# A change to a kernel

A Trainium2 kernel in Tile for eight cores. Each change is traced through the code before it is run; then its result is given, and at the end why.

## The inputs

From the reference program:

~~~python
kernel_name = 'mk_vit_tower_d1_tok_img1024_r4_7b8331'
~~~

The reference program's inputs, by name, type and shape, before any split over the cores:

~~~text
x: bfloat16 [8, 512, 256, 4]
L0_tok_weight: bfloat16 [256, 4]
L0_tok_weighted_sum: bfloat16 [256, 256]
L0_attn_qkv_w: bfloat16 [768, 256]
L0_attn_qkv_b: bfloat16 [768]
L0_attn_out_w: bfloat16 [256, 256]
L0_attn_out_b: bfloat16 [256]
L0_ffn_Wg: bfloat16 [256, 8]
L0_ffn_bg: bfloat16 [8]
L0_ffn_W1: bfloat16 [8, 256, 1024]
L0_ffn_b1: bfloat16 [8, 1024]
L0_ffn_W2: bfloat16 [8, 1024, 256]
L0_ffn_b2: bfloat16 [8, 256]
~~~

## The kernel

This version passes the check below.

~~~python
import numpy as np
from contextlib import ExitStack
from concourse import mybir, bass
from concourse.masks import make_identity
FP = mybir.dt.float32
FR = mybir.dt.float32r
BF = mybir.dt.bfloat16
I32 = mybir.dt.int32
AF = mybir.ActivationFunctionType
OP = mybir.AluOpType
AX = mybir.AxisListType
ET = mybir.EngineType
P = 128
S, D, H, HD, E, HID = 512, 256, 16, 16, 8, 1024
NT = S // P
SHUF = [HD] * 32
def input_shard_spec():
    return {"x": (("core_a", "core_b", "hbm"), None, None, None)}
def rope_tables():
    pos = np.arange(S, dtype=np.float32)
    freqs = np.arange(HD // 2, dtype=np.float32)
    inv = (1.0 / np.power(np.float32(2500.0), freqs / np.float32(HD // 2))).astype(np.float32)
    th = pos[:, None] * inv[None, :]
    c = np.repeat(np.cos(th), 2, axis=1)
    s = np.repeat(np.sin(th), 2, axis=1)
    s[:, 0::2] *= -1.0
    tab = np.stack([c, s], axis=1).astype(np.float32)
    return np.ascontiguousarray(tab.reshape(NT, P, 2 * HD).transpose(1, 0, 2))
class Buf:
    def __init__(self, key, make):
        self.key, self.make, self.users, self.slot, self.t = key, make, 0, None, None
class Op:
    def __init__(self, eng, fn, deps, use, cls):
        self.eng = eng
        self.fn, self.deps, self.use, self.cls = fn, deps, use, cls
        self.succ, self.nd, self.ready, self.path = [], 0, 0.0, 0.0
class Graph:
    LAT = 110.0
    def __init__(self, slots, filler=None, filler_cls=0):
        self.ops, self.slots, self.filler, self.filler_cls = [], slots, filler, filler_cls
    def op(self, eng, fn, deps=(), use=(), cls=0):
        o = Op(eng, fn, [d for d in deps if d is not None], list(use), cls)
        for b in o.use:
            b.users += 1
        self.ops.append(o)
        return o
    def at(self, ns):
        o = Op({}, None, [], [], 0)
        o.ready = ns
        self.ops.append(o)
        return o
    def emit(self):
        for o in self.ops:
            o.nd = len(o.deps)
            for d in o.deps:
                d.succ.append(o)
        for o in reversed(self.ops):
            tail = max((s.path for s in o.succ), default=0.0)
            o.path = tail + (min(o.eng.values()) if o.eng else 0.0) + self.LAT
        free = {k: list(range(n)) for k, n in self.slots.items()}
        busy = {}
        events = []
        avail = []
        def done(o, t):
            for s in o.succ:
                s.nd -= 1
                s.ready = max(s.ready, t + self.LAT)
                if s.nd == 0:
                    avail.append(s)
        for o in self.ops:
            if not o.eng:
                done(o, o.ready)
            elif o.nd == 0 and not o.deps:
                avail.append(o)
        now, left = 0.0, sum(1 for o in self.ops if o.eng)
        running = []
        nfill = sum(1 for o in self.ops if o.eng and o.cls >= self.filler_cls)
        while left:
            progress = True
            while progress:
                progress = False
                cand = [o for o in avail if o.ready <= now]
                cand.sort(key=lambda o: (-o.cls, -o.path))
                for o in cand:
                    engs = [e for e in o.eng if busy.get(e, 0.0) <= now]
                    if not engs:
                        continue
                    new = [b for b in o.use if b.slot is None]
                    need = {}
                    for b in new:
                        need[b.key] = need.get(b.key, 0) + 1
                    if any(len(free[k]) < n for k, n in need.items()):
                        continue
                    e = min(engs, key=lambda q: o.eng[q])
                    for b in new:
                        b.slot = free[b.key].pop(0)
                    for b in new:
                        b.t = b.make(b.slot)
                    o.fn(e)
                    busy[e] = now + o.eng[e]
                    running.append((now + o.eng[e], o))
                    avail.remove(o)
                    left -= 1
                    nfill -= o.cls >= self.filler_cls
                    progress = True
            nxt = [t for t, _ in running] + [o.ready for o in avail if o.ready > now]
            assert nxt, "no operation can start"
            if self.filler and nfill and busy.get("PE", 0.0) <= now and min(nxt) - now > 20:
                self.filler()
                busy["PE"] = now + 215
            now = min(nxt + [b for b in busy.values() if b > now])
            for r in [r for r in running if r[0] <= now]:
                running.remove(r)
                o = r[1]
                for b in o.use:
                    b.users -= 1
                    if b.users == 0:
                        free[b.key].append(b.slot)
                done(o, r[0])
        return now
def kernel(tc, ins, outs):
    nc = tc.nc
    x = ins["x"]
    out = outs[0]
    pe, dve, act, pool_e, sp = nc.tensor, nc.vector, nc.scalar, nc.gpsimd, nc.sync
    with ExitStack() as ctx:
        const = ctx.enter_context(tc.sbuf_pool(name="const", bufs=1))
        big = ctx.enter_context(tc.sbuf_pool(name="big", bufs=1))
        ps = ctx.enter_context(tc.psum_pool(name="ps", bufs=1))
        stx = ExitStack()
        stp = stx.enter_context(tc.sbuf_pool(name="stp", bufs=1))
        ctx.enter_context(tc.manual_schedule(engines={ET.PE, ET.Activation, ET.DVE, ET.Pool}))
        def bank(key, shape, dt, base=0):
            return Buf(key, lambda s: ps.tile(shape, dt, tag=f"b{base + s}", name=f"b{base + s}", bufs=1))
        def sbuf(pool, key, shape, dt):
            return Buf(key, lambda s: pool.tile(shape, dt, tag=f"{key}_{s}", name=f"{key}_{s}", bufs=1))
        def cp(e, o, i):
            if e == "ACT":
                act.copy(out=o, in_=i)
            elif e == "DVE":
                dve.tensor_copy(o, i)
            else:
                pool_e.tensor_copy(o, i)
        ident = const.tile([P, P], BF, name="ident")
        make_identity(nc, ident[:])
        act.preload_act_table_set("natural_log_exp_and_others")
        ws_nat = stp.tile([P, 2, D], BF, name="ws_nat")
        wbc = stp.tile([P, D, 4], BF, name="wbc")
        xs = [stp.tile([P, 1024], BF, name=f"x{t}") for t in range(NT)]
        qkvw_nat = stp.tile([P, 6, D], BF, name="qkvw_nat")
        tabs = stp.tile([P, NT, 2 * HD], FP, name="tabs")
        qkvb = stp.tile([P, 768], BF, name="qkvb")
        def load_x(t):
            sp.dma_start(out=xs[t][:], in_=x[0, t * P:(t + 1) * P, :, :].rearrange("p i d -> p (i d)"))
        sp.dma_start(out=ws_nat[:], in_=ins["L0_tok_weighted_sum"][:].rearrange("(h p) i -> p h i", p=P))
        act.dma_start(out=wbc[:].rearrange("p o d -> p (o d)"),
                      in_=ins["L0_tok_weight"][:].rearrange("o d -> (o d)").unsqueeze(0).to_broadcast([P, 4 * D]))
        load_x(0)
        act.dma_start(out=qkvw_nat[:], in_=ins["L0_attn_qkv_w"][:].rearrange("(c p) d -> p c d", p=P))
        load_x(1)
        act.dma_start(out=tabs[:], in_=nc.inline_tensor(rope_tables(), name="rope_tab")[:, :, :])
        load_x(2)
        act.dma_start(out=qkvb[:], in_=ins["L0_attn_qkv_b"][:].unsqueeze(0).to_broadcast([P, 768]))
        load_x(3)
        w1s, w2s = [], []
        for e in range(E):
            w1 = big.tile([P, 2, HID], BF, name=f"w1_{e}")
            sp.dma_start(out=w1[:], in_=ins["L0_ffn_W1"][e].rearrange("(k p) h -> p k h", p=P))
            w2 = big.tile([P, 8, D], BF, name=f"w2_{e}")
            sp.dma_start(out=w2[:], in_=ins["L0_ffn_W2"][e].rearrange("(k p) d -> p k d", p=P))
            w1s.append(w1)
            w2s.append(w2)
        qT = big.tile([P, 4, S], BF, name="qT")
        kT = big.tile([P, 4, S], BF, name="kT")
        vv = big.tile([P, NT, H, 32], BF, name="vv")
        h_sb = big.tile([P, NT, D], FP, name="h_sb")
        onT = big.tile([P, 4, S], FR, name="onT")
        x2T = big.tile([P, 2, S], BF, name="x2T")
        wts = big.tile([P, NT, E], FP, name="wts")
        acc = big.tile([P, NT, D], FP, name="acc")
        eps = const.tile([P, 1], FP, name="eps")
        dve.memset(eps[:], 1e-5)
        warm_in = const.tile([P, 512], BF, name="warm_in")
        dve.memset(warm_in[:], 0.0)
        rsc = stp.tile([P, 2 * H], FP, name="rsc")
        pool_e.memset(rsc[:, 0:H], 0.25 * 1024.0)
        pool_e.memset(rsc[:, H:2 * H], 1024.0)
        pads = [stp.tile([P, 2 * H, 32], BF, name=f"pad{i}") for i in range(NT)]
        chk = stp.tile([P, NT, 2 * H], FP, name="chk")
        wsT = stp.tile([P, 2, D], BF, name="wsT")
        weff = stp.tile([P, 4, 2, D], FR, name="weff")
        qkvT = stp.tile([P, 2, 768], BF, name="qkvT")
        outw_nat = const.tile([P, 2, D], BF, name="outw_nat")
        outb_nat = const.tile([P, 2], BF, name="outb_nat")
        wg = const.tile([P, 2, E], BF, name="wg")
        bgb = const.tile([P, E], BF, name="bgb")
        b1_nat = const.tile([64, P], BF, name="b1_nat")
        b2p = const.tile([P, D], BF, name="b2p")
        wpads = [const.tile([P, P], BF, name=f"wpad{t}") for t in range(NT)]
        ident_r = const.tile([P, P], FR, name="ident_r")
        outw_pad = const.tile([P, 2, H, 32], BF, name="outw_pad")
        outwT = const.tile([P, 4, D], FR, name="outwT")
        wgr = const.tile([P, 2, E], FR, name="wgr")
        b1T = const.tile([P, 64], FP, name="b1T")
        bad = const.tile([1, 1], I32, name="bad")
        G = Graph({"p": 7, "xT": 4, "xn": 2, "xnT": 2, "sq": 2, "ra": 2, "rb": 2, "sm": 12}, lambda: filler(), -99)
        CK = 1.9
        fill_b = ps.tile([P, 512], FP, tag="b7", name="b7", bufs=1)
        def filler():
            pe.matmul(fill_b[:], lhsT=warm_in[:, 0:P], rhs=warm_in[:], start=True, stop=True)
        def pbank(shape, dt):
            return bank("p", shape, dt)
        t_ws, t_w, t_qw, t_tab, t_qb = G.at(2400), G.at(3300), G.at(5000), G.at(6000), G.at(7300)
        t_x = [G.at(v) for v in (4000, 5900, 6900, 8100)]
        t_pool = G.at(11000)
        def pool_op(ns, f, deps=(), cls=0):
            return G.op({"POOL": ns}, lambda e: f(), deps, (), cls)
        def mk_pad(i):
            pool_e.memset(pads[i][:], 0.0)
            pool_e.memset(pads[i][:, 0:H, HD:HD + 1], -0.25)
            pool_e.memset(pads[i][:, H:2 * H, HD:HD + 2], 1.0)
        o_pads = [pool_op(1140, lambda i=i: mk_pad(i), cls=9 - i) for i in range(2)]
        o_pads += [pool_op(1140, lambda i=i: mk_pad(i), cls=6 - i) for i in range(2, 4)]
        o_vv = pool_op(1740, lambda: pool_e.memset(vv[:], 1.0), cls=5)
        def pool_dma(f):
            with nc.allow_non_contiguous_dma(reason="small constants"):
                f()
        def late_loads():
            pool_dma(lambda: (
                pool_e.dma_start(out=outw_nat[:], in_=ins["L0_attn_out_w"][:].rearrange("(c p) d -> p c d", p=P)),
                pool_e.dma_start(out=outb_nat[:], in_=ins["L0_attn_out_b"][:].rearrange("(c p) -> p c", p=P)),
                pool_e.dma_start(out=b1_nat[:], in_=ins["L0_ffn_b1"][:].rearrange("e (h p) -> (e h) p", p=P))))
        def late_loads2():
            pool_e.memset(b2p[:], 0.0)
            pool_e.dma_start(out=wg[:], in_=ins["L0_ffn_Wg"][:].rearrange("(k p) e -> p k e", p=P))
            pool_e.dma_start(out=bgb[:], in_=ins["L0_ffn_bg"][:].unsqueeze(0).to_broadcast([P, E]))
            pool_e.dma_start(out=b2p[0:E, :], in_=ins["L0_ffn_b2"][:])
        o_ll = pool_op(1800, late_loads, cls=3)
        o_ll2 = pool_op(1800, late_loads2, cls=2)
        def late_sets():
            pool_e.memset(outw_pad[:], 0.0)
            for t in range(NT):
                pool_e.memset(wpads[t][:], 0.0)
        o_ls = pool_op(1400, late_sets, cls=-1)
        t_ll = G.at(24000)
        def late_pool():
            pool_e.tensor_copy(outw_pad[:, :, :, 0:HD], outw_nat[:].rearrange("p c (h d) -> p c h d", d=HD))
            pool_e.tensor_copy(outw_pad[:, :, 0, HD], outb_nat[:])
        o_lp = pool_op(700, late_pool, [o_ls, o_ll, t_ll], cls=-1)
        wsb = pbank([P, 2, D], BF)
        def f_ws(e):
            for ih in range(2):
                for oh in range(2):
                    pe.transpose(wsb.t[:, ih, oh * P:(oh + 1) * P], ws_nat[:, oh, ih * P:(ih + 1) * P], ident[:])
        o_ws = G.op({"PE": 430}, f_ws, [t_ws], [wsb], cls=9)
        o_wsT = G.op({"ACT": 478, "DVE": 331}, lambda e: cp(e, wsT[:], wsb.t[:]), [o_ws], [wsb], cls=9)
        def f_weff(e, d):
            eng = dve if e == "DVE" else pool_e
            eng.tensor_tensor(weff[:, d, :, :], wsT[:], wbc[:, :, d].unsqueeze(1).to_broadcast([P, 2, D]), op=OP.mult)
        o_weff = [G.op({"DVE": 602} if d < 2 else {"POOL": 1220}, lambda e, d=d: f_weff(e, d), [o_wsT, t_w], cls=8)
                  for d in range(4)]
        o_qkvT = []
        for k in range(2):
            b = pbank([P, 768], BF)
            def f_qt(e, k=k, b=b):
                for c in range(6):
                    pe.transpose(b.t[:, c * P:(c + 1) * P], qkvw_nat[:, c, k * P:(k + 1) * P], ident[:])
            o = G.op({"PE": 768 / CK}, f_qt, [t_qw], [b])
            o_qkvT.append(G.op({"ACT": 691, "DVE": 470}, lambda e, k=k, b=b: cp(e, qkvT[:, k, :], b.t[:]), [o], [b]))
        def ln(src_fn, deps, use, cls=0, g=None, bn_cost=540):
            g = g or G
            b6 = sbuf(smp[0], "sm", [P, 10], FP)
            def f_bn(e):
                dve.bn_stats(b6.t[:, 0:6], src_fn())
                dve.bn_aggr(b6.t[:, 6:8], b6.t[:, 0:6])
            def f_rs(e):
                act.activation(b6.t[:, 8:9], b6.t[:, 7:8], AF.Ln, bias=eps[:])
                act.activation(b6.t[:, 8:9], b6.t[:, 8:9], AF.Exp, scale=-0.5)
            o1 = g.op({"DVE": bn_cost}, f_bn, deps, list(use) + [b6], cls)
            o2 = g.op({"ACT": 430}, f_rs, [o1], [b6], cls)
            return b6, o2
        smp = [stp]
        o_h, o_v, o_qT, o_kT, o_chk = [], [], [], [], []
        for t in range(NT):
            c = 4 - t
            xb, hb = pbank([P, 8, P], BF), pbank([P, D], FP)
            xT = sbuf(stp, "xT", [P, 8, P], FR)
            xv = xs[t][:].rearrange("p (ih i d) -> p d ih i", ih=2, d=4)
            def f_xt(e, xb=xb, xv=xv):
                for d in range(4):
                    for ih in range(2):
                        pe.transpose(xb.t[:, d * 2 + ih, :], xv[:, d, ih, :], ident[:])
            o1 = G.op({"PE": 1024 / CK}, f_xt, [t_x[t]], [xb], c)
            o2 = [G.op({"ACT": 478, "DVE": 598},
                       lambda e, s=s, xb=xb, xT=xT: cp(e, xT.t[:, s:s + 4, :], xb.t[:, s:s + 4, :]), [o1], [xb, xT], c)
                  for s in (0, 4)]
            def f_h(e, xT=xT, hb=hb):
                for n in range(8):
                    pe.matmul(hb.t[:], lhsT=xT.t[:, n, :], rhs=weff[:, n // 2, n % 2, :], start=n == 0, stop=n == 7)
            o3 = G.op({"PE": 2048 / CK}, f_h, o2 + o_weff, [xT, hb], c)
            st, o_rs = ln(lambda hb=hb: hb.t[:], [o3], [hb], c)
            o_h.append(G.op({"ACT": 264, "DVE": 331}, lambda e, t=t, hb=hb: cp(e, h_sb[:, t, :], hb.t[:]), [o3], [hb], -1))
            xn = sbuf(stp, "xn", [P, D], BF)
            o4 = G.op({"DVE": 452}, lambda e, xn=xn, hb=hb, st=st: dve.tensor_scalar(
                xn.t[:], hb.t[:], st.t[:, 6:7], st.t[:, 8:9], op0=OP.subtract, op1=OP.mult), [o_rs], [xn, hb, st], c)
            xnb, xnT = pbank([P, 2, P], BF), sbuf(stp, "xnT", [P, 2, P], BF)
            def f_xnt(e, xnb=xnb, xn=xn):
                for k in range(2):
                    pe.transpose(xnb.t[:, k, :], xn.t[:, k * P:(k + 1) * P], ident[:])
            o5 = G.op({"PE": 256 / CK}, f_xnt, [o4], [xnb, xn], c)
            o6 = G.op({"ACT": 264, "DVE": 200}, lambda e, xnT=xnT, xnb=xnb: cp(e, xnT.t[:], xnb.t[:]), [o5], [xnb, xnT], c)
            qb, vb = pbank([P, 512], FP), pbank([P, D], FP)
            def f_qk(e, qb=qb, xnT=xnT):
                pe.matmul(qb.t[:], lhsT=ident[:], rhs=qkvb[:, 0:512], start=True, stop=False)
                for k in range(2):
                    pe.matmul(qb.t[:], lhsT=xnT.t[:, k, :], rhs=qkvT[:, k, 0:512], start=False, stop=k == 1)
            def f_v(e, vb=vb, xnT=xnT):
                pe.matmul(vb.t[:], lhsT=ident[:], rhs=qkvb[:, 512:768], start=True, stop=False)
                for k in range(2):
                    pe.matmul(vb.t[:], lhsT=xnT.t[:, k, :], rhs=qkvT[:, k, 512:768], start=False, stop=k == 1)
            o7 = G.op({"PE": 1536 / CK}, f_qk, [o6, t_qb] + o_qkvT, [qb, xnT], c)
            o8 = G.op({"PE": 768 / CK}, f_v, [o6, t_qb] + o_qkvT, [vb, xnT], c - 1)
            o_v.append(G.op({"ACT": 264, "DVE": 331}, lambda e, t=t, vb=vb: cp(
                e, vv[:, t, :, 0:HD], vb.t[:].rearrange("p (h d) -> p h d", d=HD)), [o8, o_vv], [vb], c - 2))
            sq, ra, rb = [sbuf(stp, k, [P, 2 * H, HD], FP) for k in ("sq", "ra", "rb")]
            sm = sbuf(stp, "sm", [P, 2, 2 * H], FP) if False else Buf("sn", None)
            o9 = G.op({"ACT": 478}, lambda e, sq=sq, qb=qb: act.activation(
                sq.t[:].rearrange("p h d -> p (h d)"), qb.t[:], AF.Square), [o7], [sq, qb], c)
            sn = sbuf(stp, "sn", [P, 2, 2 * H], FP)
            def f_red(e, sq=sq, sn=sn):
                dve.tensor_reduce(sn.t[:, 0, :], sq.t[:], axis=AX.X, op=OP.add)
                dve.tensor_scalar(sn.t[:, 1, :], sn.t[:, 0, :], 1e-24, None, op0=OP.max)
            def f_rn(e, sn=sn):
                act.activation(sn.t[:, 1, :], sn.t[:, 1, :], AF.Ln, scale=float(2 ** 20))
                act.activation(sn.t[:, 1, :], sn.t[:, 1, :], AF.Exp, scale=-0.5)
            o10 = G.op({"DVE": 810}, f_red, [o9], [sq, sn], c)
            o11 = G.op({"ACT": 390}, f_rn, [o10], [sn], c)
            def f_rope(e, t=t, qb=qb, ra=ra, rb=rb):
                qk4 = qb.t[:].rearrange("p (h d two) -> p h d two", d=HD // 2, two=2)
                b4 = rb.t[:].rearrange("p h (d two) -> p h d two", two=2)
                sin4 = tabs[:, t, HD:2 * HD].rearrange("p (d two) -> p d two", two=2)
                for par in range(2):
                    dve.tensor_tensor(b4[:, :, :, par], qk4[:, :, :, 1 - par],
                                      sin4[:, :, par].unsqueeze(1).to_broadcast([P, 2 * H, HD // 2]), op=OP.mult)
                cosb = tabs[:, t, 0:HD].unsqueeze(1).to_broadcast([P, 2 * H, HD])
                dve.tensor_tensor(ra.t[:], qb.t[:].rearrange("p (h d) -> p h d", d=HD), cosb, op=OP.mult)
            o12 = G.op({"DVE": 1275}, f_rope, [o7, t_tab], [qb, ra, rb], c)
            o13 = G.op({"POOL": 1230}, lambda e, ra=ra, rb=rb: pool_e.tensor_tensor(ra.t[:], ra.t[:], rb.t[:], op=OP.add),
                       [o12], [ra, rb], c)
            def f_chk(e, t=t, sn=sn):
                pool_e.tensor_tensor(chk[:, t, :], sn.t[:, 0, :], sn.t[:, 1, :], op=OP.mult)
                pool_e.tensor_tensor(chk[:, t, :], chk[:, t, :], sn.t[:, 1, :], op=OP.mult)
            def f_pad(e, t=t, sn=sn, ra=ra):
                eng = dve if e == "DVE" else pool_e
                eng.tensor_tensor(sn.t[:, 0, :], sn.t[:, 1, :], rsc[:], op=OP.mult)
                eng.tensor_tensor(pads[t][:, :, 0:HD], ra.t[:], sn.t[:, 0, :].unsqueeze(2).to_broadcast([P, 2 * H, HD]),
                                  op=OP.mult)
            o_chk.append(G.op({"POOL": 420}, f_chk, [o11], [sn], c + 1))
            o14 = G.op({"DVE": 720, "POOL": 1210}, f_pad, [o11, o13, o_pads[t], o_chk[-1]], [sn, ra], c)
            tb = pbank([P, 8, P], BF)
            def f_pt(e, t=t, tb=tb):
                pdf = pads[t][:].rearrange("p h d -> p (h d)")
                for g in range(8):
                    pe.transpose(tb.t[:, g, :], pdf[:, g * P:(g + 1) * P], ident[:])
            o15 = G.op({"PE": 1024 / CK}, f_pt, [o14], [tb], c)
            tsl = slice(t * P, (t + 1) * P)
            o_qT.append(G.op({"DVE": 331, "ACT": 478}, lambda e, tsl=tsl, tb=tb: cp(e, qT[:, :, tsl], tb.t[:, 0:4, :]),
                             [o15], [tb], c))
            o_kT.append(G.op({"DVE": 331, "ACT": 478}, lambda e, tsl=tsl, tb=tb: cp(e, kT[:, :, tsl], tb.t[:, 4:8, :]),
                             [o15], [tb], c))
        G.slots["sn"] = 3
        o_idr = G.op({"DVE": 135}, lambda e: dve.tensor_copy(ident_r[:], ident[:]), [t_pool], [], 0)
        cm = const.tile([P, 1], FR, name="cm")
        c1 = const.tile([1, 1], FP, name="c1")
        cb = pbank([P, P], FR)
        o = G.op({"DVE": 210}, lambda e: dve.tensor_reduce(
            cm[:].bitcast(FP), chk[:].rearrange("p t h -> p (t h)"), axis=AX.X, op=OP.max), o_chk, [], 9)
        o = G.op({"PE": 100}, lambda e: pe.transpose(cb.t[0:1, :], cm[:], ident_r[:]), [o, o_idr], [cb], 9)
        def f_bad(e):
            dve.tensor_reduce(c1[:], cb.t[0:1, :].bitcast(FP), axis=AX.X, op=OP.max)
            dve.tensor_scalar(bad[:], c1[:], float(1.5 / 2 ** 20), None, op0=OP.is_gt)
        o_bad = G.op({"DVE": 330}, f_bad, [o], [cb], 9)
        regs = nc.alloc_registers("bad_norm", [ET.PE, ET.DVE])
        rh = {h.engine: h for h in regs.handles}
        G.op({"PE": 2100}, lambda e: pe.reg_load(rh[ET.PE], bad[0:1, 0:1]), [o_bad], [], 9)
        G.op({"DVE": 2100}, lambda e: dve.reg_load(rh[ET.DVE], bad[0:1, 0:1]), [o_bad] + o_qT + o_kT, [], -9)
        print("part 1", G.emit())
        stx.close()
        mx = const.tile([P, NT, H], FP, name="mx")
        pad2 = const.tile([P, H, 32], BF, name="pad2")
        with tc.If(regs):
            fbs = [ps.tile([P, S], FP, tag=f"b{j}", name=f"b{j}", bufs=1) for j in range(4)]
            qp = ps.tile([P, 4, P], BF, tag="b4", name="b4", bufs=1)
            step = tc.alloc_semaphore("true_max")
            with tc.tile_critical(name="true_max", sync_engine=ET.DVE):
                n = 0
                def run(eng, f):
                    nonlocal n
                    eng.wait_ge(step, n)
                    for ins_ in f():
                        ins_.then_inc(step, 1)
                        n += 1
                run(dve, lambda: [dve.memset(pad2[:], 0.0)])
                for t in range(NT):
                    tsl = slice(t * P, (t + 1) * P)
                    for g in range(4):
                        run(pe, lambda: [pe.matmul(
                            fbs[j][:], lhsT=qT[32 * j:32 * j + 32, g, tsl], rhs=kT[32 * j:32 * j + 32, g, :],
                            start=True, stop=True) for j in range(4)])
                        run(dve, lambda: [dve.tensor_reduce(
                            mx[:, t, g * 4 + j:g * 4 + j + 1], fbs[j][:], axis=AX.X, op=OP.max) for j in range(4)])
                    run(dve, lambda: [dve.tensor_scalar(pad2[:, :, HD + 1], mx[:, t, :], -1.0, None, op0=OP.mult)])
                    pdf = pad2[:].rearrange("p h d -> p (h d)")
                    run(pe, lambda: [pe.transpose(qp[:, g, :], pdf[:, g * P:(g + 1) * P], ident[:]) for g in range(4)])
                    run(dve, lambda: [dve.tensor_tensor(qT[:, :, tsl], qT[:, :, tsl], qp[:], op=OP.add)])
        at = ctx.enter_context(tc.sbuf_pool(name="at", bufs=1, reuse_waits="tile"))
        smp[0] = at
        CA, Q0 = 3 * P, P
        G = Graph({"s": 4, "f": 3, "sm": 6, "xf": 2, "xr": 4, "wT": 2, "pr": 2, "pt0": 8, "pt": 8, "den128": 2, "den384": 2,
                   "h1": 4, "h3": 3}, filler, 8)
        CK = 1.95
        base = {"s": 0, "f": 4}
        def pbk(key, shape, dt):
            return bank(key, shape, dt, base[key])
        def e_score(g, js, kts, q0, C, sps):
            for i, kt in enumerate(kts):
                for j in js:
                    r = slice(32 * j, 32 * j + 32)
                    pe.matmul(sps[j][:, i, :], lhsT=kT[r, g, kt * P:(kt + 1) * P], rhs=qT[r, g, q0:q0 + C],
                              start=True, stop=True)
        def e_pv(g, C, pts, ob):
            for kt in range(NT):
                for j in range(4):
                    pe.matmul(ob[32 * j:32 * j + 32, :], lhsT=vv[:, kt, g * 4 + j, :], rhs=pts[j][:, kt, :],
                              start=kt == 0, stop=kt == NT - 1)
        def norm(g, q0, C, ob, o, cls):
            den = sbuf(at, f"den{C}", [P, C], FP)
            o = G.op({"DVE": C / 0.96 + 65}, lambda e: dve.stream_shuffle(den.t[:], ob.t[:], SHUF), [o], [ob, den], cls)
            def f_rec(e):
                act.activation(den.t[:], den.t[:], AF.Ln)
                act.activation(den.t[:], den.t[:], AF.Exp, scale=-1.0)
            o = G.op({"ACT": 2 * C / 1.2 + 250}, f_rec, [o], [den], cls)
            return G.op({"DVE": C / 0.96 + 70}, lambda e: dve.tensor_tensor(
                onT[:, g, q0:q0 + C], ob.t[:], den.t[:], op=OP.mult), [o], [ob, den], cls)
        o_late = []
        for c in range(2):
            b = pbk("f", [P, 4, P], BF)
            def f_ow(e, c=c, b=b):
                for g in range(4):
                    pe.transpose(b.t[:, g, :], outw_pad[:, c, 4 * g:4 * g + 4, :].rearrange("p h d -> p (h d)"), ident[:])
            o = G.op({"PE": 512 / CK}, f_ow, [], [b], 8)
            o_late.append(G.op({"DVE": 598, "ACT": 478}, lambda e, c=c, b=b: cp(e, outwT[:, :, c * P:(c + 1) * P], b.t[:]),
                               [o], [b], 8))
        b1b = pbk("f", [P, 64], BF)
        o = G.op({"PE": 60}, lambda e: pe.transpose(b1b.t[:], b1_nat[:], ident[0:64, 0:64]), [], [b1b], 8)
        o_b1 = G.op({"DVE": 135}, lambda e: dve.tensor_copy(b1T[:], b1b.t[:]), [o], [b1b], 8)
        o_late.append(G.op({"DVE": 80}, lambda e: dve.tensor_copy(wgr[:], wg[:]), [], [], 8))
        o_on0 = []
        for g in range(4):
            pts = [sbuf(at, "pt0", [P, NT, P], BF) for j in range(4)]
            exps = []
            for js in ((0, 1), (2, 3)):
                sb = {j: pbk("s", [P, NT, P], FP) for j in js}
                o = G.op({"PE": 450}, lambda e, g=g, js=js, sb=sb: e_score(
                    g, js, range(NT), 0, P, {j: sb[j].t for j in js}), [], list(sb.values()), 9)
                for j in js:
                    exps.append(G.op({"ACT": 478}, lambda e, j=j, sb=sb, pts=pts: act.activation(
                        pts[j].t[:], sb[j].t[:], AF.Exp), [o], [sb[j], pts[j]], 9))
            ob = pbk("f", [P, P], FP)
            o = G.op({"PE": 600}, lambda e, g=g, pts=pts, ob=ob: e_pv(g, P, [p.t for p in pts], ob.t), exps, pts + [ob], 9)
            o_on0.append(norm(g, 0, P, ob, o, 9))
        def post(t, deps, cls):
            pj = pbk("f", [P, D], FP)
            def f_pj(e):
                for g in range(4):
                    pe.matmul(pj.t[:], lhsT=onT[:, g, t * P:(t + 1) * P], rhs=outwT[:, g, :], start=g == 0, stop=g == 3)
            o = G.op({"PE": 1024 / CK}, f_pj, deps, [pj], cls)
            o = G.op({"DVE": 331}, lambda e: dve.tensor_tensor(h_sb[:, t, :], h_sb[:, t, :], pj.t[:], op=OP.add), [o], [pj], cls)
            st, o = ln(lambda: h_sb[:, t, :], [o], [], cls, G)
            xf, xb = sbuf(at, "xf", [P, D], FR), pbk("f", [P, 2, P], FR)
            o = G.op({"DVE": 400}, lambda e: dve.tensor_scalar(
                xf.t[:], h_sb[:, t, :], st.t[:, 6:7], st.t[:, 8:9], op0=OP.subtract, op1=OP.mult), [o], [xf, st], cls)
            def f_x2(e):
                for k in range(2):
                    pe.transpose(xb.t[:, k, :], xf.t[:, k * P:(k + 1) * P], ident_r[:])
            o = G.op({"PE": 256 / CK}, f_x2, [o], [xf, xb], cls)
            xr = sbuf(at, "xr", [P, 2, P], FR)
            o_x = G.op({"DVE": 331, "ACT": 264}, lambda e: cp(e, x2T[:, :, t * P:(t + 1) * P], xb.t[:].bitcast(FP)), [o], [xb], cls)
            o = G.op({"DVE": 331, "ACT": 264}, lambda e: cp(e, xr.t[:], xb.t[:].bitcast(FP)), [o], [xb, xr], cls)
            gb, pr = pbk("f", [P, E], FP), sbuf(at, "pr", [P, E], FP)
            def f_g(e):
                pe.matmul(gb.t[:], lhsT=ident[:], rhs=bgb[:], start=True, stop=False)
                for k in range(2):
                    pe.matmul(gb.t[:], lhsT=xr.t[:, k, :], rhs=wgr[:, k, :], start=False, stop=k == 1)
            o = G.op({"PE": 200}, f_g, [o], [xr, gb], cls)
            o = G.op({"ACT": 100}, lambda e: act.activation(pr.t[:], gb.t[:], AF.Exp, scale=-1.0), [o], [gb, pr], cls)
            def f_w(e):
                dve.tensor_scalar(pr.t[:], pr.t[:], 1.0, None, op0=OP.add)
                dve.reciprocal(pr.t[:], pr.t[:])
                dve.scalar_tensor_tensor(wts[:, t, :], in0=pr.t[:], scalar=0.5, in1=pr.t[:], op0=OP.is_gt, op1=OP.mult)
                dve.tensor_copy(wpads[t][:, 0:E], wts[:, t, :])
            o = G.op({"DVE": 550}, f_w, [o], [pr], cls)
            wb, bb, wT = pbk("f", [P, P], BF), pbk("f", [P, D], FP), sbuf(at, "wT", [P, P], BF)
            o = G.op({"PE": 90}, lambda e: pe.transpose(wb.t[:], wpads[t][:], ident[:]), [o], [wb], cls)
            o = G.op({"DVE": 150, "ACT": 160}, lambda e: cp(e, wT.t[:], wb.t[:]), [o], [wb, wT], cls)
            o = G.op({"PE": 256 / CK}, lambda e: pe.matmul(bb.t[:], lhsT=wT.t[:], rhs=b2p[:], start=True, stop=True), [o], [wT, bb], cls)
            o = G.op({"DVE": 331}, lambda e: dve.tensor_tensor(acc[:, t, :], h_sb[:, t, :], bb.t[:], op=OP.add), [o], [bb], cls)
            return o_x, o
        def relu(e, o, i, bias):
            if e == "ACT":
                act.activation(o, i, AF.Relu, bias=bias)
            else:
                dve.tensor_scalar(o, i, bias, 0.0, op0=OP.add, op1=OP.max)
        def experts(toks, es, deps_x, acc_op, cls, key, hkey, mine=None):
            C, x0 = len(toks) * P, toks[0] * P
            pb = 512 // C
            last = dict(acc_op)
            for e_ in es:
                hT = sbuf(at, hkey, [P, 8, C], BF)
                rel = []
                for h0 in range(0, 8, pb):
                    f = pbk(key, [P, pb, C], FP)
                    def f_m1(e, e_=e_, h0=h0, f=f):
                        for i in range(pb):
                            for k in range(2):
                                pe.matmul(f.t[:, i, :], lhsT=w1s[e_][:, k, (h0 + i) * P:(h0 + i + 1) * P],
                                          rhs=x2T[:, k, x0:x0 + C], start=k == 0, stop=k == 1)
                    o = G.op({"PE": 2 * pb * C / CK}, f_m1, deps_x, [f], cls)
                    for i in range(pb):
                        ht = h0 + i
                        rel.append(G.op({"DVE": C / 0.96 + 130} if cls == 6 and ht % 4 else {"ACT": C / 1.2 + 150, "DVE": C / 0.96 + 130},
                                        lambda e, f=f, i=i, ht=ht, hT=hT, e_=e_: relu(
                                            e, hT.t[:, ht, :], f.t[:, i, :], b1T[:, e_ * 8 + ht:e_ * 8 + ht + 1]),
                                        [o], [f, hT], cls))
                for q, t in enumerate(toks):
                    y = pbk("f", [P, D], FP)
                    def f_m2(e, q=q, y=y, hT=hT, e_=e_):
                        for ht in range(8):
                            pe.matmul(y.t[:], lhsT=hT.t[:, ht, q * P:(q + 1) * P], rhs=w2s[e_][:, ht, :],
                                      start=ht == 0, stop=ht == 7)
                    o = G.op({"PE": 2048 / CK}, f_m2, rel, [y, hT], cls)
                    last[t] = G.op({"DVE": 400}, lambda e, t=t, y=y, e_=e_: dve.scalar_tensor_tensor(
                        mine[:] if mine is not None and e_ == E - 1 else acc[:, t, :], in0=y.t[:], scalar=wts[:, t, e_:e_ + 1], in1=acc[:, t, :], op0=OP.mult, op1=OP.add),
                        [o, last[t]], [y], cls)
            return last
        def gather(t):
            every = at.tile([P, 8, D], BF, name=f"every{t}")
            with tc.collective(replica_groups=[list(range(8))], shared_outs=[every[:]], sems=1) as cc:
                (recv,) = cc.sems
                cc.remote_dma_broadcast_einops(every[:], mine[t][:], remote_sem=recv, repeat="R p f -> S p R f")
                cc.wait_inc(recv, 16, acquire=[every[:]])
            sp.dma_start(out=out[:, t * P:(t + 1) * P, :].rearrange("r p f -> p r f"), in_=every[:])
        mine = [at.tile([P, D], BF, name=f"mine{t}") for t in range(NT)]
        o_x0, o_a0 = post(0, o_on0 + o_late, 9)
        o_on = []
        for g in range(4):
            pts = [sbuf(at, "pt", [P, NT, CA], BF) for j in range(4)]
            exps = []
            for kt in range(NT):
                for js in ((0, 1), (2, 3)):
                    sb = {j: pbk("s", [P, 1, CA], FP) for j in js}
                    o = G.op({"PE": 380}, lambda e, g=g, js=js, sb=sb, kt=kt: e_score(
                        g, js, (kt,), Q0, CA, {j: sb[j].t for j in js}), [], list(sb.values()), 8)
                    for j in js:
                        exps.append(G.op({"ACT": 371}, lambda e, j=j, sb=sb, pts=pts, kt=kt: act.activation(
                            pts[j].t[:, kt, :], sb[j].t[:, 0, :], AF.Exp), [o], [sb[j], pts[j]], 8))
            ob = pbk("f", [P, CA], FP)
            o = G.op({"PE": 1000}, lambda e, g=g, pts=pts, ob=ob: e_pv(g, CA, [p.t for p in pts], ob.t), exps, pts + [ob], 8)
            o_on.append(norm(g, Q0, CA, ob, o, 8))
        last0 = experts([0], range(E), [o_x0, o_b1], {0: o_a0}, 6, "f", "h1", mine[0])
        G.op({"POOL": 1}, lambda e: gather(0), [last0[0]], [], 3)
        px, pacc = [], {}
        for t in (1, 2, 3):
            a, b = post(t, o_on, 7)
            px.append(a)
            pacc[t] = b
        last = experts([1, 2, 3], range(E - 2), px, pacc, 5, "s", "h3")
        for t in (1, 2, 3):
            last.update(experts([t], range(E - 2, E), px, {t: last[t]}, 5 - t, "s", "h1", mine[t]))
            G.op({"POOL": 1}, lambda e, t=t: gather(t), [last[t]], [], 5 - t)
        print("part 2", G.emit())
~~~

## The check

Each version is built for the chip and then run in the instruction-level simulator with its race detector on. The run must end, and the outputs must be finite and agree with the reference within bounds. A version can fail by a data race, a semaphore race, a deadlock, NaN or inf, wrong values, a read of memory that it has not written, or a refusal by the build. The simulator fills memory that was never written with NaN and refuses most reads of bytes that still belong to an earlier tile. Tile gives a tile its slot at its first write; tiles of one tag take their slots in the order in which the code first writes them, while other ready work may be reordered; a deadlock over slots is found when the kernel is built.

## Change 1, to the kernel above

~~~diff
--- before.py
+++ after.py
@@ -36,8 +36,8 @@
         self.succ, self.nd, self.ready, self.path = [], 0, 0.0, 0.0
 class Graph:
     LAT = 110.0
-    def __init__(self, slots, filler=None, filler_cls=0):
-        self.ops, self.slots, self.filler, self.filler_cls = [], slots, filler, filler_cls
+    def __init__(self, slots, filler=None, filler_cls=0, fast=False):
+        self.ops, self.slots, self.filler, self.filler_cls, self.fast = [], slots, filler, filler_cls, fast
     def op(self, eng, fn, deps=(), use=(), cls=0):
         o = Op(eng, fn, [d for d in deps if d is not None], list(use), cls)
         for b in o.use:
@@ -73,6 +73,15 @@
             elif o.nd == 0 and not o.deps:
                 avail.append(o)
         now, left = 0.0, sum(1 for o in self.ops if o.eng)
+        tick, ns, fast = [0, 0.0], 0.0, self.fast
+        def pe_time(ns):
+            nonlocal fast
+            w = int(now // 3410)
+            if w != tick[0]:
+                fast = tick[1] >= 1610 and w == tick[0] + 1
+                tick[0], tick[1] = w, 0.0
+            tick[1] += ns
+            return ns if fast else ns * 1.6
         running = []
         nfill = sum(1 for o in self.ops if o.eng and o.cls >= self.filler_cls)
         while left:
@@ -97,8 +106,8 @@
                     for b in new:
                         b.t = b.make(b.slot)
                     o.fn(e)
-                    busy[e] = now + o.eng[e]
-                    running.append((now + o.eng[e], o))
+                    busy[e] = now + (pe_time(o.eng[e]) if e == "PE" else o.eng[e])
+                    running.append((busy[e], o))
                     avail.remove(o)
                     left -= 1
                     nfill -= o.cls >= self.filler_cls
@@ -107,7 +116,7 @@
             assert nxt, "no operation can start"
             if self.filler and nfill and busy.get("PE", 0.0) <= now and min(nxt) - now > 20:
                 self.filler()
-                busy["PE"] = now + 215
+                busy["PE"] = now + pe_time(270)
             now = min(nxt + [b for b in busy.values() if b > now])
             for r in [r for r in running if r[0] <= now]:
                 running.remove(r)
@@ -173,7 +182,7 @@
         qT = big.tile([P, 4, S], BF, name="qT")
         kT = big.tile([P, 4, S], BF, name="kT")
         vv = big.tile([P, NT, H, 32], BF, name="vv")
-        h_sb = big.tile([P, NT, D], FP, name="h_sb")
+        h_sb = big.tile([P, NT, D], FR, name="h_sb")
         onT = big.tile([P, 4, S], FR, name="onT")
         x2T = big.tile([P, 2, S], BF, name="x2T")
         wts = big.tile([P, NT, E], FP, name="wts")
@@ -416,17 +425,18 @@
         at = ctx.enter_context(tc.sbuf_pool(name="at", bufs=1, reuse_waits="tile"))
         smp[0] = at
         CA, Q0 = 3 * P, P
-        G = Graph({"s": 4, "f": 3, "sm": 6, "xf": 2, "xr": 4, "wT": 2, "pr": 2, "pt0": 8, "pt": 8, "den128": 2, "den384": 2,
-                   "h1": 4, "h3": 3}, filler, 8)
+        G = Graph({"s": 2, "f": 3, "sm": 6, "xf": 2, "xr": 4, "wT": 2, "pr": 2, "pt0": 4, "pt": 4, "den128": 2, "den384": 2,
+                   "h1": 4, "h3": 3}, filler, 8, True)
         CK = 1.95
-        base = {"s": 0, "f": 4}
         def pbk(key, shape, dt):
-            return bank(key, shape, dt, base[key])
-        def e_score(g, js, kts, q0, C, sps):
+            if key == "s":
+                return Buf(key, lambda s: ps.tile([P, 2, 512], FP, tag=f"s{s}", name=f"s{s}", bufs=1))
+            return bank(key, shape, dt, 4)
+        def e_score(g, js, kts, q0, C, sp_):
             for i, kt in enumerate(kts):
-                for j in js:
+                for n, j in enumerate(js):
                     r = slice(32 * j, 32 * j + 32)
-                    pe.matmul(sps[j][:, i, :], lhsT=kT[r, g, kt * P:(kt + 1) * P], rhs=qT[r, g, q0:q0 + C],
+                    pe.matmul(sp_[:, n, i * C:(i + 1) * C], lhsT=kT[r, g, kt * P:(kt + 1) * P], rhs=qT[r, g, q0:q0 + C],
                               start=True, stop=True)
         def e_pv(g, C, pts, ob):
             for kt in range(NT):
@@ -455,31 +465,33 @@
         o = G.op({"PE": 60}, lambda e: pe.transpose(b1b.t[:], b1_nat[:], ident[0:64, 0:64]), [], [b1b], 8)
         o_b1 = G.op({"DVE": 135}, lambda e: dve.tensor_copy(b1T[:], b1b.t[:]), [o], [b1b], 8)
         o_late.append(G.op({"DVE": 80}, lambda e: dve.tensor_copy(wgr[:], wg[:]), [], [], 8))
-        o_on0 = []
-        for g in range(4):
-            pts = [sbuf(at, "pt0", [P, NT, P], BF) for j in range(4)]
+        def attend(g, q0, C, per, pkey, deps, cls):
+            pts = [sbuf(at, pkey, [P, 2, NT, C], BF) for _ in range(2)]
             exps = []
-            for js in ((0, 1), (2, 3)):
-                sb = {j: pbk("s", [P, NT, P], FP) for j in js}
-                o = G.op({"PE": 450}, lambda e, g=g, js=js, sb=sb: e_score(
-                    g, js, range(NT), 0, P, {j: sb[j].t for j in js}), [], list(sb.values()), 9)
-                for j in js:
-                    exps.append(G.op({"ACT": 478}, lambda e, j=j, sb=sb, pts=pts: act.activation(
-                        pts[j].t[:], sb[j].t[:], AF.Exp), [o], [sb[j], pts[j]], 9))
-            ob = pbk("f", [P, P], FP)
-            o = G.op({"PE": 600}, lambda e, g=g, pts=pts, ob=ob: e_pv(g, P, [p.t for p in pts], ob.t), exps, pts + [ob], 9)
-            o_on0.append(norm(g, 0, P, ob, o, 9))
-        def post(t, deps, cls):
+            for k0 in range(0, NT, per):
+                for i, js in enumerate(((0, 1), (2, 3))):
+                    sb, pt, w = pbk("s", None, None), pts[i], per * C
+                    o = G.op({"PE": 60 + 2 * per * C / 1.95 / 2}, lambda e, js=js, sb=sb, k0=k0: e_score(
+                        g, js, range(k0, k0 + per), q0, C, sb.t), deps, [sb], cls)
+                    exps.append(G.op({"ACT": 2 * w / 1.2 + 51}, lambda e, sb=sb, pt=pt, k0=k0, w=w: act.activation(
+                        pt.t[:, :, k0:k0 + per, :].rearrange("p j k c -> p j (k c)"), sb.t[:, :, 0:w], AF.Exp),
+                        [o], [sb, pt], cls))
+            ob = pbk("f", [P, C], FP)
+            o = G.op({"PE": 120 + 4 * C / 1.95}, lambda e: e_pv(
+                g, C, [pts[j // 2].t[:, j % 2, :, :] for j in range(4)], ob.t), exps, pts + [ob], cls)
+            return norm(g, q0, C, ob, o, cls)
+        o_on0 = [attend(g, 0, P, NT, "pt0", [], 9) for g in range(4)]
+        def post(t, deps, cls, cls2):
             pj = pbk("f", [P, D], FP)
             def f_pj(e):
+                pe.matmul(pj.t[:], lhsT=ident_r[:], rhs=h_sb[:, t, :], start=True, stop=False)
                 for g in range(4):
-                    pe.matmul(pj.t[:], lhsT=onT[:, g, t * P:(t + 1) * P], rhs=outwT[:, g, :], start=g == 0, stop=g == 3)
-            o = G.op({"PE": 1024 / CK}, f_pj, deps, [pj], cls)
-            o = G.op({"DVE": 331}, lambda e: dve.tensor_tensor(h_sb[:, t, :], h_sb[:, t, :], pj.t[:], op=OP.add), [o], [pj], cls)
-            st, o = ln(lambda: h_sb[:, t, :], [o], [], cls, G)
+                    pe.matmul(pj.t[:], lhsT=onT[:, g, t * P:(t + 1) * P], rhs=outwT[:, g, :], start=False, stop=g == 3)
+            o_pj = G.op({"PE": 1280 / CK}, f_pj, deps, [pj], cls)
+            st, o = ln(lambda: pj.t[:], [o_pj], [pj], cls, G)
             xf, xb = sbuf(at, "xf", [P, D], FR), pbk("f", [P, 2, P], FR)
-            o = G.op({"DVE": 400}, lambda e: dve.tensor_scalar(
-                xf.t[:], h_sb[:, t, :], st.t[:, 6:7], st.t[:, 8:9], op0=OP.subtract, op1=OP.mult), [o], [xf, st], cls)
+            o = G.op({"DVE": 452}, lambda e: dve.tensor_scalar(
+                xf.t[:], pj.t[:], st.t[:, 6:7], st.t[:, 8:9], op0=OP.subtract, op1=OP.mult), [o], [xf, st, pj], cls)
             def f_x2(e):
                 for k in range(2):
                     pe.transpose(xb.t[:, k, :], xf.t[:, k * P:(k + 1) * P], ident_r[:])
@@ -487,24 +499,25 @@
             xr = sbuf(at, "xr", [P, 2, P], FR)
             o_x = G.op({"DVE": 331, "ACT": 264}, lambda e: cp(e, x2T[:, :, t * P:(t + 1) * P], xb.t[:].bitcast(FP)), [o], [xb], cls)
             o = G.op({"DVE": 331, "ACT": 264}, lambda e: cp(e, xr.t[:], xb.t[:].bitcast(FP)), [o], [xb, xr], cls)
+            o_h2 = G.op({"DVE": 331, "ACT": 264}, lambda e: cp(e, acc[:, t, :], pj.t[:]), [o_pj], [pj], cls)
             gb, pr = pbk("f", [P, E], FP), sbuf(at, "pr", [P, E], FP)
             def f_g(e):
                 pe.matmul(gb.t[:], lhsT=ident[:], rhs=bgb[:], start=True, stop=False)
                 for k in range(2):
                     pe.matmul(gb.t[:], lhsT=xr.t[:, k, :], rhs=wgr[:, k, :], start=False, stop=k == 1)
-            o = G.op({"PE": 200}, f_g, [o], [xr, gb], cls)
-            o = G.op({"ACT": 100}, lambda e: act.activation(pr.t[:], gb.t[:], AF.Exp, scale=-1.0), [o], [gb, pr], cls)
+            o = G.op({"PE": 200}, f_g, [o], [xr, gb], cls2)
+            o = G.op({"ACT": 100}, lambda e: act.activation(pr.t[:], gb.t[:], AF.Exp, scale=-1.0), [o], [gb, pr], cls2)
             def f_w(e):
                 dve.tensor_scalar(pr.t[:], pr.t[:], 1.0, None, op0=OP.add)
                 dve.reciprocal(pr.t[:], pr.t[:])
                 dve.scalar_tensor_tensor(wts[:, t, :], in0=pr.t[:], scalar=0.5, in1=pr.t[:], op0=OP.is_gt, op1=OP.mult)
                 dve.tensor_copy(wpads[t][:, 0:E], wts[:, t, :])
-            o = G.op({"DVE": 550}, f_w, [o], [pr], cls)
+            o = G.op({"DVE": 850}, f_w, [o], [pr], cls2)
             wb, bb, wT = pbk("f", [P, P], BF), pbk("f", [P, D], FP), sbuf(at, "wT", [P, P], BF)
-            o = G.op({"PE": 90}, lambda e: pe.transpose(wb.t[:], wpads[t][:], ident[:]), [o], [wb], cls)
-            o = G.op({"DVE": 150, "ACT": 160}, lambda e: cp(e, wT.t[:], wb.t[:]), [o], [wb, wT], cls)
-            o = G.op({"PE": 256 / CK}, lambda e: pe.matmul(bb.t[:], lhsT=wT.t[:], rhs=b2p[:], start=True, stop=True), [o], [wT, bb], cls)
-            o = G.op({"DVE": 331}, lambda e: dve.tensor_tensor(acc[:, t, :], h_sb[:, t, :], bb.t[:], op=OP.add), [o], [bb], cls)
+            o = G.op({"PE": 90}, lambda e: pe.transpose(wb.t[:], wpads[t][:], ident[:]), [o], [wb], cls2)
+            o = G.op({"DVE": 150, "ACT": 160}, lambda e: cp(e, wT.t[:], wb.t[:]), [o], [wb, wT], cls2)
+            o = G.op({"PE": 256 / CK}, lambda e: pe.matmul(bb.t[:], lhsT=wT.t[:], rhs=b2p[:], start=True, stop=True), [o], [wT, bb], cls2)
+            o = G.op({"DVE": 331}, lambda e: dve.tensor_tensor(acc[:, t, :], acc[:, t, :], bb.t[:], op=OP.add), [o, o_h2], [bb], cls2)
             return o_x, o
         def relu(e, o, i, bias):
             if e == "ACT":
@@ -513,24 +526,26 @@
                 dve.tensor_scalar(o, i, bias, 0.0, op0=OP.add, op1=OP.max)
         def experts(toks, es, deps_x, acc_op, cls, key, hkey, mine=None):
             C, x0 = len(toks) * P, toks[0] * P
-            pb = 512 // C
+            pb = 512 // C * (2 if key == "s" else 1)
             last = dict(acc_op)
             for e_ in es:
                 hT = sbuf(at, hkey, [P, 8, C], BF)
                 rel = []
                 for h0 in range(0, 8, pb):
                     f = pbk(key, [P, pb, C], FP)
-                    def f_m1(e, e_=e_, h0=h0, f=f):
+                    def fo(i, f=f):
+                        return f.t[:, i // (pb // 2), i % (pb // 2) * C:(i % (pb // 2) + 1) * C] if key == "s" else f.t[:, i, :]
+                    def f_m1(e, e_=e_, h0=h0, fo=fo):
                         for i in range(pb):
                             for k in range(2):
-                                pe.matmul(f.t[:, i, :], lhsT=w1s[e_][:, k, (h0 + i) * P:(h0 + i + 1) * P],
+                                pe.matmul(fo(i), lhsT=w1s[e_][:, k, (h0 + i) * P:(h0 + i + 1) * P],
                                           rhs=x2T[:, k, x0:x0 + C], start=k == 0, stop=k == 1)
                     o = G.op({"PE": 2 * pb * C / CK}, f_m1, deps_x, [f], cls)
                     for i in range(pb):
                         ht = h0 + i
-                        rel.append(G.op({"DVE": C / 0.96 + 130} if cls == 6 and ht % 4 else {"ACT": C / 1.2 + 150, "DVE": C / 0.96 + 130},
-                                        lambda e, f=f, i=i, ht=ht, hT=hT, e_=e_: relu(
-                                            e, hT.t[:, ht, :], f.t[:, i, :], b1T[:, e_ * 8 + ht:e_ * 8 + ht + 1]),
+                        rel.append(G.op({"DVE": C / 0.96 + 130} if cls == 6 and ht < 7 else {"ACT": C / 1.2 + 150, "DVE": C / 0.96 + 130},
+                                        lambda e, fo=fo, i=i, ht=ht, hT=hT, e_=e_: relu(
+                                            e, hT.t[:, ht, :], fo(i), b1T[:, e_ * 8 + ht:e_ * 8 + ht + 1]),
                                         [o], [f, hT], cls))
                 for q, t in enumerate(toks):
                     y = pbk("f", [P, D], FP)
@@ -551,27 +566,13 @@
                 cc.wait_inc(recv, 16, acquire=[every[:]])
             sp.dma_start(out=out[:, t * P:(t + 1) * P, :].rearrange("r p f -> p r f"), in_=every[:])
         mine = [at.tile([P, D], BF, name=f"mine{t}") for t in range(NT)]
-        o_x0, o_a0 = post(0, o_on0 + o_late, 9)
-        o_on = []
-        for g in range(4):
-            pts = [sbuf(at, "pt", [P, NT, CA], BF) for j in range(4)]
-            exps = []
-            for kt in range(NT):
-                for js in ((0, 1), (2, 3)):
-                    sb = {j: pbk("s", [P, 1, CA], FP) for j in js}
-                    o = G.op({"PE": 380}, lambda e, g=g, js=js, sb=sb, kt=kt: e_score(
-                        g, js, (kt,), Q0, CA, {j: sb[j].t for j in js}), [], list(sb.values()), 8)
-                    for j in js:
-                        exps.append(G.op({"ACT": 371}, lambda e, j=j, sb=sb, pts=pts, kt=kt: act.activation(
-                            pts[j].t[:, kt, :], sb[j].t[:, 0, :], AF.Exp), [o], [sb[j], pts[j]], 8))
-            ob = pbk("f", [P, CA], FP)
-            o = G.op({"PE": 1000}, lambda e, g=g, pts=pts, ob=ob: e_pv(g, CA, [p.t for p in pts], ob.t), exps, pts + [ob], 8)
-            o_on.append(norm(g, Q0, CA, ob, o, 8))
+        o_x0, o_a0 = post(0, o_on0 + o_late, 9, 8)
+        o_on = [attend(g, Q0, CA, 1, "pt", [], 8) for g in range(4)]
         last0 = experts([0], range(E), [o_x0, o_b1], {0: o_a0}, 6, "f", "h1", mine[0])
         G.op({"POOL": 1}, lambda e: gather(0), [last0[0]], [], 3)
         px, pacc = [], {}
         for t in (1, 2, 3):
-            a, b = post(t, o_on, 7)
+            a, b = post(t, o_on, 7, 5.5)
             px.append(a)
             pacc[t] = b
         last = experts([1, 2, 3], range(E - 2), px, pacc, 5, "s", "h3")
~~~

### Trace

**Step 1. Hunks in order.**
- `Graph.__init__` and `emit` gain `fast`, `tick` and `pe_time`. This is host-side time only, and can alter the emission order.
- Filler time becomes `pe_time(270)`.
- `h_sb` changes from FP to FR, with the same bytes.
- The slot table changes: `"s": 2`, `"pt0": 4`, `"pt": 4`, and `base` is removed. `pbk("s")` now makes `[P, 2, 512]` FP tiles with tags `s0` and `s1` from `ps`; the other key uses base 4.
- `e_score` writes `sp_[:, n, i*C:(i+1)*C]`.
- `attend` replaces two attention loops; `pts` are `[P, 2, NT, C]`.
- `post` adds the residual through PE into `pj`, copies `pj` to `acc`, and takes `cls2`.
- `experts` doubles `pb` for key "s" and indexes through `fo`.
- The call sites change to match.

**Step 2. Host scheduler.** Could `pe_time` fail in Python? `fast` and `now` are locals of `emit`, and `nonlocal fast` binds to the former. `now` is assigned on the line before `tick`, so it exists at every call. `busy[e]` is set before `running.append((busy[e], o))`. Class 5.5 only enters `-o.cls` and `o.cls >= self.filler_cls`. No hand-written semaphore count depends on these numbers, so this closes.

**Step 3. `h_sb` as FR.** Part 1 writes it with `cp(e, h_sb[:, t, :], hb.t[:])`, so ACT or DVE converts FP PSUM data to FR; the copies into `xT` write FR too. The first new reader is `pe.matmul(pj.t[:], lhsT=ident_r[:], rhs=h_sb[:, t, :], start=True, stop=False)`. Both operands are FR in SBUF, and the output is 256 fp32 columns, half a bank. `ident_r` is written by `o_idr` in part 1. The four following matmuls use `start=False`, so by the PSUM page of the Trainium skill they add where the first one set the bits. No other group opens in that bank, because each `f` tile has its own bank. The sum is h plus the projection, as before.

**Step 4. `acc` in `post`.** Who writes `acc` before it is read? `o_h2` does, through `cp(e, acc[:, t, :], pj.t[:])`. The later add has deps `[o, o_h2]` and reads `acc` and `bb`, one PSUM input only. `pj` is held by `o_pj`, bn_stats, `xf` and `o_h2`, all of which list it in `use` (`f_rs` does not read it). Two engines may want `pj`'s bank, but Tile serialises same-bank accesses. The data flow closes.

**Step 5. `e_score` and `attend`, by hand.** For t=0, `per = NT = 4`, C=128, with one trip k0=0. Pair (0,1) gives n=0 for row group 0 in bank 0 of the tile and n=1 for row group 32 in bank 1. Column ranges are i=0: 0–128, i=2: 256–384, i=3: 384–512, all within one bank. The two row tiles write different banks, which the PSUM page requires.

Pair (2,3) takes a second `s` slot. For the rest, `per=1`, C=384, k0 = 0, 1, 2, 3, and each matmul writes columns 0–384. The exp reads `sb.t[:, :, 0:w]` with w = 512 or 384. Its destination `pt.t[:, :, k0:k0+per, :]` merges (k c): either k is full and contiguous, or k has size 1. The four exps on one `pt` cover k0 0–3 before PV reads it. PV picks `pts[j // 2].t[:, j % 2, :, :]`: j=0 is (0,0), j=2 is (1,0), j=3 is (1,1), matching the pairs. The lambdas bind loop variables as defaults, and `g`, `q0` and `pts` belong to one call. The indices are right.

**Step 6. `experts` with key "s".** For C=384, pb = 1·2 = 2 and h0 = 0, 2, 4, 6; `fo(0)` is bank 0 columns 0–384 and `fo(1)` is bank 1. For C=128, pb = 8 and h0 = 0 only; `fo(3)` is bank 0 columns 384–512, `fo(4)` is bank 1 columns 0–128, and `fo(7)` is bank 1 columns 384–512. Each i finishes k=0 and k=1 before the next i starts, so a later `start=True` clears bits but no data still to be added to. For key "f", pb = 4 and `f.t[:, i, :]` is unchanged. `fo` binds `f` as a default. Correct.

**Step 7. SBUF space.** `pt0` was 8 slots of 4·128·2 = 1024 B and becomes 4 of 2048 B. `pt` was 8 of 3072 B and becomes 4 of 6144 B. There is no growth.

**Step 8. Host slots of key "f".** Three slots now carry a `pj` that lives longer. Could three `pj` block everything? Each is freed after `xf` and `o_h2`, neither of which takes an `f` slot. `xf` has two slots, so two `pj` can go and make room for `xb`.

A `y` is freed only after `last[t]`, which waits for the gate chain that itself needs `gb`, `wb` and `bb`. Three waiting `y` tiles would trip the assertion "no operation can start". The gate chain has the higher class (8 over 6, 5.5 over 5), and a `y` follows eight relus, so the chain should usually finish first. This remains a small risk that depends on the simulated times.

**Step 9. PSUM space.** Which tags does `ps` hold in the new build? Part 1 uses key "p" with 7 slots through `bank`, with base 0: tags `b0` to `b6`. `fill_b` adds `b7` and stays live, because `filler` writes it in part 2 as well. That is eight tags of one bank each, 8 × 2048 = 16384 B, the whole 16 KiB per partition. The If block reuses `b0` to `b4` by name.

The old part 2 also reused names: `base = {"s": 0, "f": 4}` gave `b0`–`b3` and `b4`–`b6`. The new part 2 keeps `b4`–`b6` but asks `ps.tile([P, 2, 512], FP, tag=f"s{s}", ...)`. One such tile is 2·512·4 = 4096 B, two banks, and `s0` plus `s1` take four banks.

Do `s0` and `s1` land on the banks of `b0`–`b3`? Sharing goes by tag: tiles of the same tag share its `bufs` slots, and a different tag has its own. `ps` is entered once with `ctx.enter_context(tc.psum_pool(name="ps", bufs=1))`, and no line closes it or opens a second PSUM pool between the parts. Only `stx.close()` runs there, and it frees SBUF. The sum over tags is 8 + 2·2 = 12 banks, 24576 B against 16384 B.

An allocator that hands dead tags' banks to new tags would fit this exactly: `b0`–`b3` are dead in part 2, four banks free for four needed. No printed line shows such reuse across tags in one open pool.

**Step 10. Weighing.** The arithmetic of attention, `post` and the experts holds, and no unordered access was found. The `f`-slot stall of step 8 is only possible. The PSUM total of step 9 is met at build time on every schedule if tags reserve their banks, as tag-wise sharing indicates. The doubt left is whether the pool recycles the banks of dead tags; if it does, the riskiest access is the two-bank exp read, closed by the `e_score` dependency. The forecast is a refusal for lack of PSUM space.

Verdict before the run: the build refuses it (chance of passing: 40 in 100).

### Result

The version was refused by the build.

~~~text
ValueError: Not enough space for pool "ps" with 24 kb per partition, max_allocated=0 in MemoryType.PSUM. There was 8 banks left
Pool allocated at kernel.py:167
~~~

## Trying a fix

Step 9 found it: `ps` reserves `b0`–`b7` (16 KiB) plus two-bank `s0` and `s1` (8 KiB), the message's 24 kb, against the 8 banks left. The repair gives `b0`–`b3` a pool that closes after the If, so their banks can serve `s0` and `s1`.

~~~diff
--- before.py
+++ after.py
@@ -137,9 +137,12 @@
         big = ctx.enter_context(tc.sbuf_pool(name="big", bufs=1))
         ps = ctx.enter_context(tc.psum_pool(name="ps", bufs=1))
+        stq = ExitStack()
+        psa = stq.enter_context(tc.psum_pool(name="psa", bufs=1))
         stx = ExitStack()
         stp = stx.enter_context(tc.sbuf_pool(name="stp", bufs=1))
         ctx.enter_context(tc.manual_schedule(engines={ET.PE, ET.Activation, ET.DVE, ET.Pool}))
         def bank(key, shape, dt, base=0):
-            return Buf(key, lambda s: ps.tile(shape, dt, tag=f"b{base + s}", name=f"b{base + s}", bufs=1))
+            return Buf(key, lambda s: (psa if base + s < 4 else ps).tile(
+                shape, dt, tag=f"b{base + s}", name=f"b{base + s}", bufs=1))
         def sbuf(pool, key, shape, dt):
             return Buf(key, lambda s: pool.tile(shape, dt, tag=f"{key}_{s}", name=f"{key}_{s}", bufs=1))
@@ -399,5 +402,5 @@
         pad2 = const.tile([P, H, 32], BF, name="pad2")
         with tc.If(regs):
-            fbs = [ps.tile([P, S], FP, tag=f"b{j}", name=f"b{j}", bufs=1) for j in range(4)]
+            fbs = [psa.tile([P, S], FP, tag=f"b{j}", name=f"b{j}", bufs=1) for j in range(4)]
             qp = ps.tile([P, 4, P], BF, tag="b4", name="b4", bufs=1)
             step = tc.alloc_semaphore("true_max")
@@ -423,4 +426,6 @@
                     run(pe, lambda: [pe.transpose(qp[:, g, :], pdf[:, g * P:(g + 1) * P], ident[:]) for g in range(4)])
                     run(dve, lambda: [dve.tensor_tensor(qT[:, :, tsl], qT[:, :, tsl], qp[:], op=OP.add)])
+        stq.close()
+        psb = ctx.enter_context(tc.psum_pool(name="psb", bufs=1))
         at = ctx.enter_context(tc.sbuf_pool(name="at", bufs=1, reuse_waits="tile"))
         smp[0] = at
@@ -431,5 +436,5 @@
         def pbk(key, shape, dt):
             if key == "s":
-                return Buf(key, lambda s: ps.tile([P, 2, 512], FP, tag=f"s{s}", name=f"s{s}", bufs=1))
+                return Buf(key, lambda s: psb.tile([P, 2, 512], FP, tag=f"s{s}", name=f"s{s}", bufs=1))
             return bank(key, shape, dt, 4)
         def e_score(g, js, kts, q0, C, sp_):
~~~

`ps` keeps `b4`–`b7`, four banks; `psa` and later `psb` take four each and are never open together, so the peak is eight. The host schedule is unchanged by the pools. The new risk is the hand-over of banks between two PSUM pools inside the manual schedule and after the If, for which only `stx.close()` is a precedent. A second fault could also show, since the refused version never ran in the simulator. Chance of passing: 80 in 100.

The patched version was refused by the build.

~~~text
[INTERNAL_ERROR] [NCC_INLA001] Unhandled exception with message: === BIR verification failed ===
Reason: Instruction output is consumed by FP32r matmult I-576 but is not rounded to FP32r
Instruction: I-570
Opcode: TensorReduce
Instruction Source: (TensorReduce: I-570)Source Kernel "test_kernel:timed_kernel"File "kernel.py",line 388
~~~

### A second try, on top of the first

The first fault is gone: the PSUM message is absent, and another refusal shows. Instruction I-570 is a `TensorReduce` at line 388 of the patched file. By the hunk headers and the three lines added above it, that is the reduce of `chk`. It writes `cm[:].bitcast(FP)`, so plain fp32 words land in an FR tile. The next step, `pe.transpose(cb.t[0:1, :], cm[:], ident_r[:])`, reads them as FR and is likely the consumer I-576. These lines also stand in the passing kernel, so which line of the change exposes them does not follow from the message. A repair can make what writes `cm` produce FR. Reducing into an fp32 tile and copying it rounds as the `ident_r` copy does. No other printed FR tile is written through a bitcast.

~~~diff
--- before.py
+++ after.py
@@ -384,8 +384,11 @@
         o_idr = G.op({"DVE": 135}, lambda e: dve.tensor_copy(ident_r[:], ident[:]), [t_pool], [], 0)
         cm = const.tile([P, 1], FR, name="cm")
+        cmf = const.tile([P, 1], FP, name="cmf")
         c1 = const.tile([1, 1], FP, name="c1")
         cb = pbank([P, P], FR)
-        o = G.op({"DVE": 210}, lambda e: dve.tensor_reduce(
-            cm[:].bitcast(FP), chk[:].rearrange("p t h -> p (t h)"), axis=AX.X, op=OP.max), o_chk, [], 9)
+        def f_cm(e):
+            dve.tensor_reduce(cmf[:], chk[:].rearrange("p t h -> p (t h)"), axis=AX.X, op=OP.max)
+            dve.tensor_copy(cm[:], cmf[:])
+        o = G.op({"DVE": 210}, f_cm, o_chk, [], 9)
         o = G.op({"PE": 100}, lambda e: pe.transpose(cb.t[0:1, :], cm[:], ident_r[:]), [o, o_idr], [cb], 9)
         def f_bad(e):
~~~

The reduce now writes an fp32 tile that no matmul reads, and `cm` has one writer, an FR `tensor_copy` of the accepted kind. Tile orders the reduce, the copy and the transpose. The threshold `1.5 / 2 ** 20` lies well above the usual value near `1 / 2 ** 20`, so rounding should not flip it. Extra space is one word per partition. The open risk is that the passing kernel carried the same write, so another trigger, or a simulator fault behind it, may remain. Chance of passing: 66 in 100.

The patched version passed the check.

The run confirms that both refusals are gone. The last two builds differ only in the `cm` hunk, so that hunk removes the second refusal. No run shows why those lines, unchanged from the passing kernel, were refused; the first patch's pool split may have exposed them as well as the change. The patch cures the fault for the check and keeps the change whole; it adds one more DVE copy. It was not run on a chip. `cmf` takes a padded slot, not "one word per partition".

## Why change 1 failed

Without `offset=`, every tag of an open pool keeps its own space, and a dead tag does not lend its banks to a new one; the builder sizes the pool as a whole. Before the change part 2 asked `ps` only for names that already existed, so its tags never outgrew PSUM.

The second refusal has its own ground: here an operand that a matmul reads as FP32r is not rounded to FP32r by the instruction that produces it, the `TensorReduce`. A write through `bitcast(FP)` is not such a rounding; a `tensor_copy` into the FR tile is. The passing kernel holds the same write and transpose and was not refused for them, and no run shows what brought the refusal on afterwards. With the rounded copy in place the build accepts the kernel.

On a chip. The build refuses this version, so no program exists and nothing reaches a chip.

The trace in hindsight. The forecast was right, and step 9 decided it. What that step left open, whether an open pool gives the banks of dead tags to new tags, the first refusal settles: it does not. The stall over `f` slots in step 8 did not occur: the patched version keeps `"f": 3` and the same classes, and it built and passed. The refusal over FP32r rounding was not foreseen: step 3 looked at `h_sb` and `ident_r` as FR operands and not at `cm`, which the change leaves as it was.

To carry over. When a change gives PSUM tiles new tags, without `offset=`, in a pool that stays open, add up the banks of all tags the pool ever uses, each times its `bufs` and including those no longer in use, add those of the other PSUM pools open at the same time, and compare with 8. Look for the line that closes the old pool before counting its banks as free. For each FR tile that TensorE reads, check also whether a reduce, copy or other arithmetic instruction writes it through a bitcast to fp32 instead of as FR.
